# A change to a kernel

A Trainium2 kernel in raw Bass. Each change is traced through the code before it is run; then its result is given, and at the end why.

## The kernel

This version passes the check below. Parts that the changes do not touch are left out, as marked.

~~~python
from contextlib import ExitStack
import concourse.bass as bass
from concourse import mybir
F32 = mybir.dt.float32
BF16 = mybir.dt.bfloat16
I32 = mybir.dt.int32
ALU = mybir.AluOpType
ACT = mybir.ActivationFunctionType
AX = mybir.AxisListType.X
P = 128
EPS = 1e-5
NEG = -1e30
BAD_ROW = 1 << 20
class Chain:
    def __init__(self, eng, sem):
        self.eng, self.sem, self.n = eng, sem, 0
    def after(self, ins):
        ins.then_inc(self.sem, 1)
        self.n += 1
    def sync(self):
        self.eng.wait_ge(self.sem, self.n)
    def link(self, ins):
        self.after(ins)
        self.sync()
    def restart(self):
        self.sync()
        self.eng.sem_clear(self.sem)
        self.n = 0
def build(nc, d, out, sorted0, sorted1, ydram):
    B, S, C = d["L0_attn_x"].shape
    E = d["L0_ffn_router_w"].shape[0]
# ... lines 32 to 34 left out
    H, LH, HD, W, NL = 16, 8, 8, 32, 64
    T = S // P
    NT = B * T
    FC = F // P
# ... lines 39 to 41 left out
    NB = S // W
# ... lines 43 to 46 left out
    x_v = d["L0_attn_x"].rearrange("b (t p) c -> p (b t) c", p=P)
# ... lines 48 to 50 left out
    with ctx:
        def sb(name, shape, dt=F32):
            return ctx.enter_context(nc.sbuf_tensor(name, shape, dt))
        def sem(name):
            return ctx.enter_context(nc.semaphore(name))
        x_all = sb("x_all", [P, NT, C])
# ... lines 57 to 83 left out
        rwT = sb("rwT", [C, 2, E])
# ... lines 85 to 87 left out
        rb_bc = sb("rb_bc", [P, E])
# ... lines 89 to 91 left out
        bparts = sb("bparts", [1, 3, 3 * C], BF16)
# ... lines 93 to 104 left out
        lg = sb("lg", [P, NT, E])
# ... lines 106 to 115 left out
        gate = sb("gate", [P, 2, NT])
# ... lines 117 to 127 left out
        st_all = sb("st_all", [P, NT, 6])
        mean = sb("mean", [P, NT])
        nq = sb("nq", [P, NT])
        st4 = sb("st4", [P, T, 6])
        mv4 = sb("mv4", [P, T, 2])
        rstd = sb("rstd", [P, NT])
# ... lines 134 to 144 left out
        psum = ctx.enter_context(nc.psum_tensor("psum", [P, 8, 512], F32))
        s_x = sem("s_x")
# ... lines 147 to 153 left out
        s_chain = sem("s_chain")
        s_achain = sem("s_achain")
        s_tr = sem("s_tr")
        s_trc = sem("s_trc")
        s_split = sem("s_split")
        s_phase = sem("s_phase")
# ... lines 160 to 165 stand in the diff
        s_root = sem("s_root")
        s_rt = sem("s_rt")
        s_rex = sem("s_rex")
        s_rps = sem("s_rps")
        s_slot = sem("s_slot")
        s_sc = sem("s_sc")
# ... lines 172 to 174 left out
        def alone(eng):
            eng.sem_inc(s_alone, 1)
# ... lines 177 to 182 left out
        raw_r = view(2 * C, parts=E).rearrange("p (n c) -> p n c", n=2)
        raw_b = view(P, parts=E * FC)
        brow = view(3 * C, parts=1)
        bres = view(3 * C, parts=1)
        N_W = 15
        def load_list(eng, sem_, pairs):
# ... lines 189 to 196 stand in the diff
                (raw[:, 3:5, :], d["L0_attn_Wv"].rearrange("k o c -> o k c")),
                (raw[:, 5, :], d["L0_attn_Wo"]),
                (raw_r[:, 0, :], d["L0_ffn_router_w"]),
                (raw_r[:, 1, :], d["L1_ffn_gate_w"]),
                (raw_e, d["L0_ffn_expert_w"].rearrange("e o c -> o e c")),
                (raw_b, d["L1_ffn_b1"].rearrange("e (j f) -> (e j) f", f=P)),
                (lng[:, :], d["L0_attn_ln_g"].rearrange("(c o) -> c o", o=1)),
                (lnb[:, :], d["L0_attn_ln_b"].rearrange("(c o) -> c o", o=1)),
                (bo_row[:, :], d["L0_attn_bo"].rearrange("(o c) -> o c", o=1)),
                (brow[:, 0:C], d["L0_attn_bq"].rearrange("(o c) -> o c", o=1)),
# ... lines 207 to 212 stand in the diff
                v = dst.rearrange("(n p) c -> p n c", p=P)
                sp.dma_start(v, pre_row.unsqueeze(1).to_broadcast([P, dst.shape[0] // P, ROW])).then_inc(sem_, 16)
            load_list(sp, s_w2, [
                (glr[:, 0, :], d["L1_attn_gate_local_w"].rearrange("h e -> (h e)").partition_broadcast(P)),
                (glr[:, 1, :], d["L1_attn_gate_remote_w"].rearrange("h e -> (h e)").partition_broadcast(P)),
                (wq1[:, :], d["L1_attn_wq"]),
# ... lines 219 to 232 left out
        def setup_pool(g):
            ch = Chain(g, s_pool)
# ... lines 235 to 255 left out
            def keep(view, pattern, base, mult, fill=0.0, op=ALU.is_ge):
                ch.link(g.affine_select(out=view, in_=view, compare_op=op, fill=fill, base=base, pattern=pattern,
                                        channel_multiplier=mult))
# ... lines 259 to 283 left out
        def setup_pe(pe):
# ... lines 285 to 296 left out
            mm.then_inc(s_tr, 1)
            pe.wait_ge(s_trc, 1)
            pe.matmul(psum[:, 4, 0:C], lnb[:, 0:1].to_broadcast([C, P]), woT[:, :], start=True, stop=False)
            pe.wait_ge(s_split, 1)
            pe.matmul(psum[:, 4, 0:C], ones_row, bo_row[:, :], start=False, stop=True).then_inc(s_tr, 1)
        def setup_dve(v):
# ... lines 303 to 313 stand in the diff
                                     psum[:, 0, C:3 * C].rearrange("p (k c) -> p k c", k=NK),
                                     ident[:, :].unsqueeze(1).to_broadcast([P, NK, C]), ALU.add))
            ch.after(v.tensor_tensor(wvT[:, 0, :], psum[:, 0, 3 * C:4 * C], ident[:, :], ALU.add))
            ch.after(v.tensor_tensor(wvT[:, 1, :], psum[:, 1, 0:C], ident[:, :], ALU.add))
            ch.after(v.tensor_copy(rwT[:, :, :].rearrange("p a e -> p (a e)"), psum[:, 1, 2 * C:2 * C + 2 * E]))
            ch.after(v.tensor_scalar(wog[:, :], psum[:, 1, C:2 * C], lng[:, 0:1], None, ALU.mult))
# ... lines 320 to 327 left out
            ch.restart()
        def layer1_dve(v):
            ch = Chain(v, s_chain)
# ... lines 331 to 333 left out
            ch.after(v.tensor_scalar(head_m[:, :], head_m[:, :], SCORE, None, ALU.mult))
            ch.after(v.tensor_scalar(gk_m[:, :], block1[0:64, :], SCORE, None, ALU.mult))
            ch.after(v.tensor_scalar(wgk[:, :], wgk[:, :], NL / S, None, ALU.mult))
            ch.after(v.tensor_scalar(wgv[:, :], wgv[:, :], NL / S, None, ALU.mult))
            ch.after(v.tensor_scalar(wout[:, :], wout[:, :], 0.5, None, ALU.mult))
            ch.link(v.tensor_tensor(glr[:, :, :], glr[:, :, :], wq1[:, :].unsqueeze(1).to_broadcast([C, 2, C]),
                                    ALU.mult))
            ch.link(v.tensor_reduce(wg16[:, :, :], glr[:, :, :].rearrange("p a (h e) -> p a h e", e=HD), AX,
                                    ALU.add))
            ch.after(v.tensor_copy(wgate[:, :, :, :], wg16[:, :, :].unsqueeze(3).to_broadcast([C, 2, H, HD])))
            ch.restart()
        def batch(bt):
            return bt[0] + bt[1] * 2
        def two_deep(eng, stage):
            stage(eng, None, (0, 0))
            with eng.Fori(0, B // 2 - 1) as i:
                stage(eng, (0, i), (1, i))
# ... lines 351 to 428 stand in the diff
                    r = cur[0] % 2
                    k = batch(cur) + B * layer
                    pe.wait_ge(s_xn, k + 1)
                    pe.wait_ge(s_xT2, k + 1)
                    for t in range(T):
                        mm = pe.transpose(psum[:, r, t * P:(t + 1) * P], xns[r][:, t, :], ident[:, :])
# ... lines 435 to 453 stand in the diff
                    act.wait_ge(s_tp, k + 3)
                    act.wait_ge(s_lg, k + 1)
                    act.activation(xns_T[r], psum[:, r, :], ACT.Copy).then_inc(s_xT, 1)
                    act.activation(xnT_all[:, bass.ds(b * S, S)], psum[:, r, :], ACT.Copy).then_inc(s_xT2, 1)
        def bc_e(a):
            return a.unsqueeze(2).to_broadcast([P, NT, E])
# ... lines 460 to 467 stand in the diff
            v.engine_nop().then_inc(s_rt, 1)
            def first_of(dst, src, peak):
                ch.link(v.tensor_tensor(rc[:, :, :], src, bc_e(peak), ALU.is_equal))
                ch.link(v.tensor_tensor(rc[:, :, :], rc[:, :, :],
                                        desc[:, :].unsqueeze(1).to_broadcast([P, NT, E]), ALU.mult))
                ch.link(v.tensor_reduce(tie[:, :], rc[:, :, :], AX, ALU.max))
                ch.link(v.tensor_tensor(dst, rc[:, :, :], bc_e(tie[:, :]), ALU.is_equal))
            first_of(m1[:, :, :], lg[:, :, :], top[:, :])
            mask = m1
            if layer:
                ch.link(v.tensor_scalar(rd[:, :, :], m1[:, :, :], NEG, None, ALU.mult))
                ch.link(v.tensor_tensor(rd[:, :, :], rd[:, :, :], lg[:, :, :], ALU.add))
# ... lines 480 to 485 left out
            v.wait_ge(s_rex, layer + 1)
            ch.link(v.tensor_reduce(den[:, :], ex[:, :, :], AX, ALU.add))
            ch.link(v.reciprocal(gate[:, 0, :], den[:, :]))
            if layer:
                ch.link(v.tensor_tensor(rc[:, :, :], ex[:, :, :], m2[:, :, :], ALU.mult))
                ch.link(v.tensor_reduce(tie[:, :], rc[:, :, :], AX, ALU.add))
                ch.link(v.tensor_tensor(gate[:, 1, :], tie[:, :], gate[:, 0, :], ALU.mult))
            v.wait_ge(s_rps, layer + 1)
# ... lines 494 to 496 left out
            src, dst = ra, rc
            step = 1
            while step < NT:
                ch.after(v.tensor_copy(dst[:, 0:step, :], src[:, 0:step, :]))
                ch.link(v.tensor_tensor(dst[:, step:NT, :], src[:, step:NT, :], src[:, 0:NT - step, :], ALU.add))
                src, dst = dst, src
                step *= 2
            ch.link(v.tensor_copy(cnt[:, :], src[:, NT - 1, :]))
            ch.link(v.tensor_tensor(rd[:, :, :], src[:, :, :], tot, ALU.subtract))
# ... lines 506 to 508 left out
            ch.link(v.tensor_tensor(c3, cnt[:, :].unsqueeze(2).to_broadcast([P, E, NT]),
                                    big_t[:, :].unsqueeze(1).to_broadcast([P, E, NT]), ALU.is_gt))
# ... lines 511 to 519 left out
            ch.link(v.tensor_tensor(dst2[:, :], src2[:, :], cnt[:, :], ALU.subtract))
            ch.link(v.tensor_scalar(dst2[:, :], dst2[:, :], float(P), None, ALU.mult))
            ch.link(v.tensor_tensor(rd[:, :, :], rd[:, :, :], dst2[:, :].unsqueeze(1).to_broadcast([P, NT, E]),
                                    ALU.add))
            for c, m in ((0, m1), (1, m2))[:layer + 1]:
                ch.link(v.tensor_tensor(rc[:, :, :], rd[:, :, :], m[:, :, :], ALU.mult))
# ... lines 526 to 528 left out
            ch.link(v.tensor_tensor(c4, kidx[:, 0:nt].unsqueeze(2).to_broadcast([P, nt, E]),
                                    src2[:, :].unsqueeze(1).to_broadcast([P, nt, E]), ALU.is_ge))
            ch.link(v.tensor_reduce(kexp[:, 0:nt], c4, AX, ALU.add))
            ch.link(v.tensor_scalar(expert[:, layer, 0:nt], kexp[:, 0:nt], float(E - 1), None, ALU.min))
            ch.restart()
            v.engine_nop().then_inc(s_slot, 1)
        def routing_act(act, layer):
            act.wait_ge(s_rt, 3 * layer + 1)
            act.activation(ex[:, :, :], ra[:, :, :], ACT.Exp).then_inc(s_rex, 1)
        def routing_pe(pe, layer):
            pe.wait_ge(s_rt, 3 * layer + 2)
# ... lines 540 to 542 left out
        def scatter_pool(g, layer, choice, dst):
            g.wait_ge(s_slot, layer + 1)
            g.wait_ge(s_cp, B * (layer + 1) + 2)
            g.wait_ge(s_pre[layer], 16)
            for t in range(NT):
                g.indirect_dma_start(out=dst, out_offset=bass.IndirectOffsetOnAxis(ap=slot[:, choice, t:t + 1], axis=0),
# ... lines 549 to 585 left out
        (a_q, a_tqr, a_uqr, a_zqr, a_sqr, a_nsq, a_nsu, a_k, a_tkr, a_ukr, a_k2r, a_red, a_root, b_all) = (
            sem(n) for n in ("a_q a_tqr a_uqr a_zqr a_sqr a_nsq a_nsu a_k a_tkr a_ukr a_k2r a_red a_root "
# ... lines 588 to 621 left out
        def expert0(eng, grp, j):
            return eng.value_load(expert[0:1, 0, bass.ds(batch(grp) * 4 + j, 1)], min_val=0, max_val=E - 1)
        def group_pe_transposes(pe, grp):
            r = grp[0] % 2
            pe.wait_ge(g_ld[r], (uses(grp) + 1) * 16)
            alone(pe)
# ... lines 628 to 630 left out
        def group_pe_products(pe, grp):
            experts = [expert0(pe, grp, j) for j in range(4)]
            pe.wait_ge(g_xTr, batch(grp) + 1)
            alone(pe)
            pe.wait_ge(g_yr, batch(grp) + 1)
            alone(pe)
            for j in range(4):
                e = experts[j]
                pe.matmul(psum[:, 3, j * C:(j + 1) * C], g_xT[:, j * P:(j + 1) * P],
                          weT[:, bass.ds(e, 1), :].rearrange("p a f -> p (a f)"), start=True, stop=False)
                mm = pe.matmul(psum[:, 3, j * C:(j + 1) * C], ones_row,
                               eb_row[:, bass.ds(e, 1), :].rearrange("p a f -> p (a f)"), start=False, stop=True)
# ... lines 643 to 652 left out
        def group_pool(g, grp):
            r = grp[0] % 2
            g.wait_ge(g_yr, batch(grp) + 2)
            alone(g)
            for j in range(4):
                g.indirect_dma_start(out=ydram, out_offset=bass.IndirectOffsetOnAxis(
                    ap=g_x[r][:, j, C + 1:C + 2].bitcast(I32), axis=0), in_=g_y[r][:, j, :], in_offset=None,
                    bounds_check=ydram.shape[0] - 1, oob_is_err=False).then_inc(g_sc[r], 16)
        def feat_pe(pe, prev, cur):
            if cur:
                b, r = batch(cur), cur[0] % 2
                pe.wait_ge(a_ld[r], (cur[1] + (cur[0] // 2 + 1)) * 16)
                pe.wait_ge(a_uqr, b + 1)
                pe.matmul(psum[:, r, :], b3[:, 0:C], onesb[0:3, :], start=True, stop=False)
                pe.matmul(psum[:, r, :], wqT[:, :], a_xT[r], start=False, stop=True).then_inc(a_q, 1)
                pe.wait_ge(a_ukr, b + 1)
# ... lines 669 to 683 left out
        def feat_act(act, prev, cur):
            if cur:
                b, r = batch(cur), cur[0] % 2
                act.wait_ge(a_q, b + 1)
                act.wait_ge(a_zqr, b + 1)
                act.activation(a_uq[r], psum[:, r, :], ACT.Tanh, scale=0.5).then_inc(a_tqr, 1)
                act.wait_ge(a_k, b + 1)
                act.wait_ge(a_ukr, b + 1)
                act.activation(a_tk[r], keys_psum(r), ACT.Tanh, scale=0.5).then_inc(a_tkr, 1)
            if prev:
                b = batch(prev)
                act.wait_ge(a_ukr, b + 3)
                act.wait_ge(a_red, b + 1)
                act.activation(a_k2, a_uk[:, bass.ds(b * 2 * S, 2 * S)], ACT.Square, bias=1.0).then_inc(a_k2r, 1)
            if cur:
                b, r = batch(cur), cur[0] % 2
                act.wait_ge(a_uqr, b + 3)
                act.wait_ge(a_nsq, b)
                act.activation(a_sq[r], a_uq[r], ACT.Square, bias=1.0).then_inc(a_sqr, 1)
        def feat_dve(v, prev, cur):
            if cur:
                b, r = batch(cur), cur[0] % 2
                v.wait_ge(a_tqr, b + 1)
                v.scalar_tensor_tensor(out=a_uq[r], in0=a_uq[r], scalar=1.0, in1=psum[:, r, :], op0=ALU.add,
                                       op1=ALU.mult).then_inc(a_uqr, 1)
                v.wait_ge(a_uqr, b + 3)
                v.tensor_scalar(a_zqs[:, bass.ds(b * S, S)], a_uq[r], 1.0, None, ALU.add).then_inc(a_zqr, 1)
                v.wait_ge(a_tkr, b + 1)
                v.scalar_tensor_tensor(out=a_uk[:, bass.ds(b * 2 * S, 2 * S)], in0=a_tk[r], scalar=1.0,
                                       in1=keys_psum(r), op0=ALU.add, op1=ALU.mult).then_inc(a_ukr, 1)
            if prev:
                b, r = batch(prev), prev[0] % 2
                v.wait_ge(a_k2r, b + 1)
                v.tensor_reduce(a_nn[:, bass.ds(b * NN, NKN)], a_k2.rearrange("p (n e) -> p n e", e=HD), AX,
                                ALU.add).then_inc(a_red, 1)
                v.wait_ge(a_nsq, b + 2)
                v.tensor_copy(a_nn[:, bass.ds(b * NN + NKN, NQN)], psum[:, 6 + r, 0:NQN]).then_inc(a_nsu, 1)
        def roots_act(act):
            act.wait_ge(a_red, 1 + B)
            act.wait_ge(a_nsu, 2 + B)
            act.activation(a_nn, a_nn, ACT.Sqrt).then_inc(a_root, 1)
        def roots_dve(v):
# ... lines 726 to 728 left out
            v.wait_ge(a_zqr, 2 + B)
            v.wait_ge(a_sqr, B)
            v.sem_inc(b_all, 1)
        def state_pe(pe, three, two, one, grp):
# ... lines 733 to 750 left out
            if two:
                b, r = batch(two), two[0] % 2
                pe.wait_ge(b_bd, b + 1)
                alone(pe)
# ... lines 755 to 767 left out
            if one:
                b, r = batch(one), one[0] % 2
                pe.wait_ge(b_kh, b + 1)
                for k in range(NK):
                    for t in range(T):
                        mm = pe.matmul(psum[:, 0, k * NG:(k + 1) * NG], a_kh[r][:, t, k, :],
                                       xr_all[:, bass.ds(b * T + t, 1), 0:NG].rearrange("p a c -> p (a c)"),
# ... lines 775 to 777 left out
        def state_act(act, three, two, one, grp):
# ... lines 779 to 783 left out
            if three:
                b, r = batch(three), three[0] % 2
                act.wait_ge(b_rl, b + 1)
                for t in range(T):
                    ins = act.activation(a_on[:, t, :], a_o[r][:, t, :], ACT.Identity, bias=a_nb[:, t:t + 1],
                                         scale=a_rl[:, t:t + 1])
                ins.then_inc(b_on, 1)
# ... lines 791 to 803 left out
            if two:
                b = batch(two)
                act.wait_ge(b_ve, b + 1)
                act.activation(a_ve[:, :], a_ve[:, :], ACT.Sqrt).then_inc(b_sq, 1)
            group_results(act, grp)
        def state_dve(v, three, two, one, grp):
            ch = Chain(v, s_chain)
            if three:
                v.wait_ge(b_sq, batch(three) + 1)
                ch.link(v.reciprocal(a_rl[:, :], a_ve[:, :]))
                v.scalar_tensor_tensor(out=a_nb[:, :], in0=mv4[:, :, 0], scalar=-1.0, in1=a_rl[:, :], op0=ALU.mult,
                                       op1=ALU.mult).then_inc(b_rl, 1)
                v.wait_ge(b_rl, batch(three) + 1)
            if one:
                b, r = batch(one), one[0] % 2
                ch.after(v.reciprocal(a_kn[:, :], a_nn[:, bass.ds(b * NN, NKN)]))
                ch.after(v.reciprocal(a_rq[r][:, :], a_nn[:, bass.ds(b * NN + NKN, NQN)]))
            if two:
                b, r = batch(two), two[0] % 2
                v.wait_ge(b_st, b + 1)
                for k in range(NK):
                    ch.after(v.scalar_tensor_tensor(out=a_s[:, k, :], in0=bv_bc[:, k, :],
                                                    scalar=a_G[r][:, k, C:C + 1],
                                                    in1=psum[:, 2, 2 * C + k * C:2 * C + (k + 1) * C],
                                                    op0=ALU.mult, op1=ALU.add))
                ch.sync()
                ch.link(v.tensor_tensor(a_s[:, 0, :], a_s[:, 0, :], a_s[:, 1, :], ALU.mult))
                v.tensor_tensor(a_bd, a_s[:, 0, :], bmask[:, :, :].rearrange("p h e -> p (h e)"),
                                ALU.mult).then_inc(b_bd, 1)
                v.wait_ge(b_bd, b + 1)
            alone(v)
            ch.sync()
            if one:
                b, r = batch(one), one[0] % 2
                v.scalar_tensor_tensor(out=a_kh[r].rearrange("p t k (h e) -> p (t k h) e", e=HD),
                                       in0=a_uk[:, bass.ds(b * 2 * S, 2 * S)].rearrange("p (n e) -> p n e", e=HD),
                                       scalar=1.0, in1=a_kn[:, :].unsqueeze(2).to_broadcast([P, NKN, HD]),
                                       op0=ALU.add, op1=ALU.mult).then_inc(b_kh, 1)
                v.wait_ge(b_kh, b + 1)
            if two:
                b, r = batch(two), two[0] % 2
                v.wait_ge(b_out, b + 1)
                ch.link(v.tensor_tensor(a_o[r].rearrange("p t (h e) -> p (t h) e", e=HD),
                                        psum[:, 4, :].rearrange("p (h e) -> p h e", e=HD),
                                        a_rq[r][:, :].unsqueeze(2).to_broadcast([P, T * H, HD]), ALU.mult))
                for t in range(T):
                    ch.after(v.bn_stats(st4[:, t, :], a_o[r][:, t, :]))
# ... lines 851 to 854 left out
                v.tensor_scalar(a_ve[:, :], mv4[:, :, 1], EPS, None, ALU.add).then_inc(b_ve, 1)
            alone(v)
            ch.restart()
        def state_pool(g, three, two, one, grp):
            if three:
                b = batch(three)
                g.wait_ge(b_w, b + 2)
                alone(g)
                xb = x_all[:, bass.ds(b * T, T), :]
                g.tensor_tensor(xb, xb, a_w.rearrange("p (t c) -> p t c", t=T), ALU.add).then_inc(b_xu, 1)
            group_pool(g, grp)
        def states(eng, stage):
            stage(eng, None, None, (0, 0), (0, 0))
            stage(eng, None, (0, 0), (1, 0), (1, 0))
            with eng.Fori(0, B // 2 - 1) as i:
# ... lines 870 to 873 left out
        def bias_pool(g):
            g.wait_ge(s_bo, 1)
            g.wait_ge(s_phase, 6)
            with g.Fori(0, B) as b:
                xb = x_all[:, bass.ds(b * T, T), :]
                g.tensor_tensor(xb, xb, bo_bc[:, :].unsqueeze(1).to_broadcast([P, T, C]), ALU.add).then_inc(s_bo, 1)
# ... lines 880 to 890 left out
        def steps(eng, lead, lag, step):
            for k in range(-lead, RING):
                step(k, 0, k)
            with eng.Fori(1, NT1 // RING - 1) as i:
# ... lines 895 to 905 left out
        def ffn_sp(sp):
            sv = sorted1.rearrange("(n p) c -> p n c", p=P)
            def step(k, i, r):
                t = tile(k, i, r, -1)
                if t:
# ... lines 911 to 915 left out
                    sp.dma_start(f_w1[rr % 4], w1[:, bass.ds(e, 1), :].rearrange("p a f -> p (a f)")).then_inc(
                        f_w[rr % 4], 16)
                t = tile(k, i, r, 0)
                if t:
# ... lines 920 to 925 left out
                    sp.dma_start(f_x[rr], sv[:, bass.ds(n, 1), :].rearrange("p a c -> p (a c)")).then_inc(
# ... lines 927 to 957 left out
        def ffn_act(act):
            def step(k, i, r):
# ... lines 960 to 965 left out
                if t:
# ... lines 967 to 969 left out
                    for j in range(FC):
                        ins = act.activation(f_hT[rr % 4][:, j * P:(j + 1) * P],
                                             psum[:, 2 + rr % 2, j * P:(j + 1) * P], ACT.Relu,
                                             bias=b1T[:, bass.ds(e * FC + j, 1)])
                    ins.then_inc(f_hTr, 1)
# ... lines 975 to 999 left out
        def y0_loads(sp):
            for r in range(2):
                sp.wait_ge(g_sc[r], 64 * (NGR // 2))
            for b in range(B):
                if b >= 2:
                    sp.wait_ge(s_yu, b - 1)
                sp.dma_start(yl[b % 2], y_v[:, 0, b * T:(b + 1) * T, :]).then_inc(s_yl[b % 2], 16)
        start_views()
        W2 = 2 * W
        XP = W + S
# ... lines 1010 to 1074 left out
        def attn1_init(g):
            ch = Chain(g, s_pool)
# ... lines 1077 to 1099 left out
        def attn1_pe(pe, prev, cur, nxt):
# ... lines 1101 to 1131 left out
            def scores(u):
                o, rdy = begin(acc(f"S{u}", cur))
                if u < 8:
                    if u == 0:
                        pe.wait_ge(c_qr, batch(cur) + 1)
                    pe.matmul(o, selq[:, :, :].rearrange("p h q -> p (h q)"),
                              lmask[:, 0 if u == 0 else 1, :, :].rearrange("p k j -> p (k j)").unsqueeze(1)
                              .to_broadcast([P, G, 2 * W2]), start=True, stop=False, skip_group_check=True)
# ... lines 1140 to 1145 left out
                else:
# ... lines 1147 to 1150 left out
                    pe.matmul(o, selr[:, :], gmask[:, t, :].unsqueeze(1).to_broadcast([P, LH, NL]), start=True,
# ... lines 1152 to 1188 left out
            def tail(name):
                if not prev:
                    return
                if name == "remT":
                    pe.wait_ge(c_remr, batch(prev) + 1)
                    o, rdy = begin(pt_bank("remT", prev))
                    alone(pe)
# ... lines 1196 to 1228 left out
        def attn1_act(act, prev, cur, nxt):
# ... lines 1230 to 1233 left out
            def queries(heads):
                o, free = bank(acc("Q", nxt))
                for h in heads:
                    ins = act.activation(c_q[:, :, h, :], o.rearrange("p (n q) -> p n q", n=NB), ACT.Copy,
                                         scale=head_m[:, h:h + 1])
                if G - 1 in heads:
                    ins.then_inc(free, 1)
            def keys(groups):
                o, free = bank(acc("K", nxt))
                for g in groups:
                    ins = act.activation(c_kz[:, g, W:XP], o, ACT.Copy, scale=row_m[:, g:g + 1])
                if G - 1 in groups:
                    ins.then_inc(free, 1)
                    act.wait_ge(free, acc("K", nxt)[3] + 1)
                    act.sem_inc(c_qr, 1)
            def gates(name, dst):
                o, free = bank(acc(name, cur))
                act.activation(dst, o, ACT.Tanh, scale=0.5).then_inc(free, 1)
                if name == "gr":
                    act.wait_ge(free, acc("gr", cur)[3] + 1)
                    act.sem_inc(c_tr_, 1)
            def window_values(hf, bt):
                o, free = bank(acc(f"V{hf}", bt))
                ov = o.rearrange("p (j g e) -> p j g e", j=4, g=G)
                for bb in range(2):
                    row = slice(64 * bb, 64 * bb + 64)
                    ins = act.activation(c_v[row, 4 * hf:4 * hf + 4, :, bb, 0:W], ov[row, :, :, :], ACT.Copy)
                ins.then_inc(free, 1)
                act.wait_ge(free, acc(f"V{hf}", bt)[3] + 1)
                act.sem_inc(c_vr[hf], 1)
            def latent_queries():
# ... lines 1265 to 1267 left out
                act.sem_inc(c_gqr, 1)
            def latent_values():
                o, free = bank(acc("GV", cur))
                ov = o[:, 0:LAT].rearrange("p (j b e) -> p j b e", j=LH // 2, b=2)
                for bb in range(2):
                    row = slice(64 * bb, 64 * bb + 64)
                    ins = act.activation(c_gv[row, :, bb, 0:HD], ov[row, :, bb, :], ACT.Copy)
                ins.then_inc(free, 1)
                act.wait_ge(free, acc("GV", cur)[3] + 1)
                act.sem_inc(c_vr[2], 1)
            def tail():
# ... lines 1279 to 1281 left out
                act.sem_inc(c_rTr, 1)
# ... lines 1283 to 1287 left out
            for s in range(U):
# ... lines 1289 to 1292 left out
                if bt:
# ... lines 1294 to 1296 left out
                    act.sem_inc(c_pTr, 1)
# ... lines 1298 to 1320 left out
        def attn1_dve(v, prev, cur, nxt):
            ch = Chain(v, s_chain)
# ... lines 1323 to 1332 left out
            def latent_keys():
                o, free = bank(pt_bank("GK", cur))
                v.tensor_tensor(c_gk[0:LAT, :, :], o[0:LAT, 0:NL].unsqueeze(1).to_broadcast([LAT, LH, NL]),
                                gk_m[:, 0:LH].unsqueeze(2).to_broadcast([LAT, LH, NL]), ALU.mult).then_inc(free, 1)
                v.wait_ge(free, pt_bank("GK", cur)[3] + 1)
                v.sem_inc(c_gkr, 1)
            def joined():
                o, free = bank(acc("remo", prev))
                v.scalar_tensor_tensor(out=c_cb, in0=c_tr, scalar=1.0, in1=o, op0=ALU.add,
                                       op1=ALU.mult).then_inc(free, 1)
                v.wait_ge(free, acc("remo", prev)[3] + 1)
                v.tensor_tensor(c_cb, c_cb, c_lg, ALU.add).then_inc(c_cbr, 1)
            def onto_stream():
                o, free = bank(acc("out", prev))
                xb = x_all[:, bass.ds(batch(prev) * T, T), :]
                v.tensor_tensor(xb, xb, o.rearrange("p (t c) -> p t c", t=T), ALU.add).then_inc(free, 1)
            def normalise(u, bt):
# ... lines 1350 to 1354 left out
                ch.link(v.reciprocal(c_rs, ov[:, :, e]))
                if u < 8:
                    ch.link(v.tensor_tensor(c_rm, c_rs.unsqueeze(2).to_broadcast([P, 8, G]),
                                            row_m[:, :].unsqueeze(1).to_broadcast([P, 8, G]), ALU.mult))
                    v.tensor_tensor(c_z[u // 4][:, u % 4 * 2:u % 4 * 2 + 2, :, :]
                                    .rearrange("p k g (h e) -> p (k g) h e", h=G),
                                    ov[:, :, 0:W].rearrange("p n (h e) -> p n h e", h=G),
                                    c_rm.unsqueeze(3).to_broadcast([P, 8, G, HD]), ALU.mult).then_inc(c_zr, 1)
                    v.wait_ge(c_zr, batch(bt) * 8 + (u + 1))
                    v.sem_inc(ofree, 1)
                else:
                    v.tensor_tensor(c_rem[:, u - 8, :].rearrange("p (h e) -> p h e", h=LH), ov[:, :, 0:HD],
                                    c_rs.unsqueeze(2).to_broadcast([P, LH, HD]), ALU.mult).then_inc(ofree, 1)
                    v.wait_ge(ofree, o_bank(u, bt)[3] + 1)
            def gated(hf, bt):
# ... lines 1370 to 1373 left out
                v.scalar_tensor_tensor(out=c_lg[:, h2], in0=c_tl[:, h2], scalar=1.0,
                                       in1=o[:, 0:S // 2], op0=ALU.add, op1=ALU.mult).then_inc(free, 1)
# ... lines 1376 to 1378 left out
            for s in range(U):
                if cur:
# ... lines 1381 to 1385 left out
                    v.tensor_tensor(c_sx[s % 2].rearrange("p (n j) -> p n j", n=8), sv,
                                    c_mx.unsqueeze(2).to_broadcast([P, 8, W2]), ALU.subtract).then_inc(c_sxr, 1)
                    v.wait_ge(c_sxr, batch(cur) * U + (s + 1))
                    v.sem_inc(free, 1)
# ... lines 1390 to 1399 left out
                if s == 2 and prev:
                    v.sem_inc(c_remr, 1)
# ... lines 1402 to 1406 left out
            alone(v)
            ch.restart()
        def attn1(eng, stage):
            stage(eng, None, None, (0, 0))
            stage(eng, None, (0, 0), (1, 0))
            with eng.Fori(0, B // 2 - 1) as i:
# ... lines 1413 to 1428 left out
        def last_sp(sp):
# ... lines 1430 to 1437 left out
            for b in range(B):
# ... lines 1439 to 1441 left out
                sp.dma_start(out_v[:, b * T:(b + 1) * T, :], x_all[:, b * T:(b + 1) * T, :]).then_inc(s_out, 16)
            sp.wait_ge(s_out, 16 * B)
        def last_act(act):
            with act.Fori(0, B // Z) as i:
                for r in range(Z):
                    b = i * Z + r
                    act.wait_ge(z_ld[r], (i + 1) * 32)
                    for t in range(T):
                        ins = act.activation(z_y[r][:, 0, t, :], z_y[r][:, 0, t, :], ACT.Copy,
                                             scale=gate[:, 0, bass.ds(b * T + t, 1)])
                    ins.then_inc(z_s, 1)
        def last_dve(v):
            ch = Chain(v, s_chain)
            with v.Fori(0, B // Z) as i:
                for r in range(Z):
                    b = i * Z + r
                    v.wait_ge(z_ld[r], (i + 1) * 32)
                    for t in range(T):
                        n = b * T + t
                        xt = x_all[:, bass.ds(n, 1), :].rearrange("p a c -> p (a c)")
                        ch.after(v.scalar_tensor_tensor(out=xt, in0=z_y[r][:, 1, t, :],
                                                        scalar=gate[:, 1, bass.ds(n, 1)], in1=xt,
                                                        op0=ALU.mult, op1=ALU.add))
                    v.wait_ge(z_s, b + 1)
                    alone(v)
                    ch.sync()
                    xb = x_all[:, bass.ds(b * T, T), :]
                    v.tensor_tensor(xb, xb, z_y[r][:, 0, :, :], ALU.add).then_inc(z_x, 1)
                    ch.restart()
        block = ctx.enter_context(nc.Block())
        @block.sync
        def _(sp):
            setup_loads(sp)
            late_loads(sp)
            sp.wait_ge(s_split, 2)
            for k in range(3):
                sp.dma_start(b3[k:k + 1, :], bparts[:, k, :]).then_inc(s_b3, 16)
# ... lines 1479 to 1490 left out
        def _(g):
# ... lines 1492 to 1494 left out
            states(g, state_pool)
            attn1_init(g)
            scatter_pool(g, 1, 0, sorted1)
            ids1(g)
            scatter_pool(g, 1, 1, sorted1)
# ... lines 1500 to 1506 stand in the diff
            routing_act(act, 0)
            two_deep(act, feat_act)
# ... lines 1509 to 1515 stand in the diff
            act.wait_ge(c_init, 1)
            attn1(act, attn1_act)
            phase_end(act, 5)
            ffn_act(act)
# ... lines 1520 to 1535 stand in the diff
            two_deep(v, feat_dve)
            roots_dve(v)
            states(v, state_dve)
# ... lines 1539 to 1546 stand in the diff
            attn1(v, attn1_dve)
            phase_end(v, 5)
            v.wait_ge(s_w3, 48)
            ffn_dve(v)
            last_dve(v)
        @block.tensor
# ... lines 1553 to 1578 left out
def kernel(**inputs):
# ... lines 1580 to 1589 left out
    rows = shape[0] * shape[1]
    experts = inputs["L0_ffn_router_w"].shape[0]
    out = nc.dram_tensor("out_0_dram", shape, F32, kind="ExternalOutput").ap()
    sorted0 = nc.dram_tensor("sorted0", (rows + experts * P, shape[2] + 2), F32, kind="Internal").ap()
    sorted1 = nc.dram_tensor("sorted1", (2 * rows + experts * P, shape[2] + 2), F32, kind="Internal").ap()
    ydram = nc.dram_tensor("ydram", (2 * rows, shape[2]), F32, kind="Internal").ap()
# ... lines 1596 to 1598 left out
~~~

## The check

Each version is built for the chip and then run in the instruction-level simulator with its race detector on. The run must end, and the outputs must be finite and agree with the reference within bounds. A version can fail by a data race, a semaphore race, a deadlock, NaN or inf, wrong values, a read of memory that it has not written, or a refusal by the build. The simulator fills memory that was never written with NaN and refuses most reads of bytes that still belong to an earlier tile. The race detector takes semaphore waits and drains, with what follows from them, as order. Queue order serves between TensorE's matmuls and transposes, except in the row-tile case below; on another engine it does not order a compute instruction's write after an earlier compute instruction's read, whatever the distance. It also counts as data races, when nothing orders them, two engines on one PSUM bank and 32-partition quadrant, reads included; two matmuls from different row tiles of one tiling mode into one bank and quadrant; and two Pool instructions in which different Q7 cores both read or both write the same 16 partitions, the cores being counted from each operand's start partition. A wait on an engine's compute instruction covers its earlier compute instructions. Most reads of SBUF or PSUM bytes last written under another tensor's name are refused, padding included.

## Change 1, to the kernel above

~~~diff
--- before.py
+++ after.py
@@ -160,6 +160,7 @@
         s_xn = sem("s_xn")
         s_tp = sem("s_tp")
         s_xT = sem("s_xT")
+        s_lgu = sem("s_lgu")
         s_lg = sem("s_lg")
         s_cp = sem("s_cp")
         s_stat = sem("s_stat")
@@ -189,8 +190,6 @@
             for dst, src in pairs:
                 eng.dma_start(dst, src).then_inc(sem_, 16)
         def setup_loads(sp):
-            for b in range(B):
-                sp.dma_start(x_all[:, b * T:(b + 1) * T, :], x_v[:, b * T:(b + 1) * T, :]).then_inc(s_x, 16)
             load_list(sp, s_w, [
                 (raw[:, 0, :], d["L0_attn_Wq"]),
                 (raw[:, 1:3, :], d["L0_attn_Wk"].rearrange("k o c -> o k c")),
@@ -207,6 +206,8 @@
                 (brow[:, C:3 * C], d["L0_attn_bk"].rearrange("(o k) c -> o (k c)", o=1)),
                 (bv_bc[:, :, :], d["L0_attn_bv"].partition_broadcast(P)),
                 (rb_bc[:, :], d["L0_ffn_router_b"].partition_broadcast(P))])
+            for b in range(B):
+                sp.dma_start(x_all[:, b * T:(b + 1) * T, :], x_v[:, b * T:(b + 1) * T, :]).then_inc(s_x, 16)
         N_W2 = 11
         def late_loads(sp):
             def prefill(dst, sem_):
@@ -303,11 +304,6 @@
             ch = Chain(v, s_chain)
             v.memset(ones_row, 1.0).then_inc(s_split, 1)
             v.wait_ge(s_w, 16 * N_W)
-            ch.link(v.tensor_copy(bparts[:, 0, :], brow[:, :]))
-            ch.link(v.tensor_tensor(bres[:, :], brow[:, :], bparts[:, 0, :], ALU.subtract))
-            ch.link(v.tensor_copy(bparts[:, 1, :], bres[:, :]))
-            ch.link(v.tensor_tensor(bres[:, :], bres[:, :], bparts[:, 1, :], ALU.subtract))
-            v.tensor_copy(bparts[:, 2, :], bres[:, :]).then_inc(s_split, 1)
             v.wait_ge(s_tr, 1)
             ch.after(v.tensor_tensor(wqT[:, :], psum[:, 0, 0:C], ident[:, :], ALU.add))
             ch.after(v.tensor_tensor(wkT[:, :].rearrange("p (k c) -> p k c", k=NK),
@@ -351,78 +347,79 @@
                 stage(eng, (1, i), (2, i))
             stage(eng, (B - 2, 0), (B - 1, 0))
             stage(eng, (B - 1, 0), None)
+        def biases_dve(v):
+            ch = Chain(v, s_chain)
+            ch.link(v.tensor_copy(bparts[:, 0, :], brow[:, :]))
+            ch.link(v.tensor_tensor(bres[:, :], brow[:, :], bparts[:, 0, :], ALU.subtract))
+            ch.link(v.tensor_copy(bparts[:, 1, :], bres[:, :]))
+            ch.link(v.tensor_tensor(bres[:, :], bres[:, :], bparts[:, 1, :], ALU.subtract))
+            v.tensor_copy(bparts[:, 2, :], bres[:, :]).then_inc(s_split, 1)
+            v.wait_ge(s_split, 2)
+            ch.restart()
         start_views(8200)
         xns = [view(T * C).rearrange("p (t c) -> p t c", t=T) for _ in range(2)]
         xns_T = [view(T * P) for _ in range(2)]
         yl = [view(T * C).rearrange("p (t c) -> p t c", t=T) for _ in range(2)]
         s_yl = [sem(f"s_yl{r}") for r in range(2)]
         s_yu = sem("s_yu")
-        def norm_dve_stats(v, layer):
-            ch = Chain(v, s_chain)
-            with v.Fori(0, B // 2) as i:
-                for r in range(2):
-                    b = i * 2 + r
-                    t0 = b * T
-                    if layer:
-                        v.wait_ge(s_yl[r], 16 * (i + 1))
-                        for t in range(T):
-                            xt = x_all[:, bass.ds(t0 + t, 1), :].rearrange("p a c -> p (a c)")
-                            g1 = gate[:, 0, bass.ds(t0 + t, 1)]
-                            ch.after(v.scalar_tensor_tensor(out=xt, in0=yl[r][:, t, :], scalar=g1, in1=xt,
-                                                            op0=ALU.mult, op1=ALU.add))
-                        ch.sync()
-                        v.sem_inc(s_yu, 1)
-                    for t in range(T):
-                        xt = x_all[:, bass.ds(t0 + t, 1), :].rearrange("p a c -> p (a c)")
-                        ch.after(v.bn_stats(st_all[:, bass.ds(t0 + t, 1), :].rearrange("p a c -> p (a c)"), xt))
-                    ch.restart()
-            me, qe, mo, qo = (st_all[:, :, k] for k in (1, 2, 4, 5))
-            ch.after(v.tensor_tensor(mean[:, :], me, mo, ALU.add))
-            ch.after(v.tensor_tensor(rstd[:, :], me, mo, ALU.subtract))
-            ch.link(v.tensor_tensor(nq[:, :], qe, qo, ALU.add))
-            ch.link(v.tensor_tensor(rstd[:, :], rstd[:, :], rstd[:, :], ALU.mult))
-            ch.after(v.tensor_scalar(mean[:, :], mean[:, :], 0.5, None, ALU.mult))
-            ch.link(v.scalar_tensor_tensor(out=rstd[:, :], in0=rstd[:, :], scalar=C / 4.0, in1=nq[:, :],
-                                           op0=ALU.mult, op1=ALU.add))
-            v.tensor_scalar(rstd[:, :], rstd[:, :], 1.0 / C, EPS, ALU.mult, ALU.add).then_inc(s_stat, 1)
-            ch.restart()
-            v.wait_ge(s_root, layer + 1)
-            ch.link(v.reciprocal(rstd[:, :], rstd[:, :]))
-            ch.restart()
-        def norm_dve_rows(v, layer):
-            def rows(i):
-                for r in range(2):
-                    b = i * 2 + r
-                    k = B * layer + b
-                    v.wait_ge(s_tp, k + 1)
-                    v.wait_ge(s_cp, k + 1)
-                    for t in range(T):
-                        xt = x_all[:, bass.ds(b * T + t, 1), :].rearrange("p a c -> p (a c)")
-                        ins = v.tensor_scalar(xns[r][:, t, :], xt, mean[:, bass.ds(b * T + t, 1)],
-                                              rstd[:, bass.ds(b * T + t, 1)], ALU.subtract, ALU.mult)
-                    ins.then_inc(s_xn, 1)
+        s_xT2 = sem("s_xT2")
+        s_rn = sem("s_rn")
+        NP2 = B // 2
+        def norm_dve(v, layer):
+            def statistics(i):
+                ch = Chain(v, s_chain)
+                tiles = [i * 2 * T + t for t in range(2 * T)]
+                if layer:
+                    for t, n in enumerate(tiles):
+                        if t % T == 0:
+                            v.wait_ge(s_yl[t // T], 16 * (i + 1))
+                        xt = x_all[:, bass.ds(n, 1), :].rearrange("p a c -> p (a c)")
+                        ch.after(v.scalar_tensor_tensor(out=xt, in0=yl[t // T][:, t % T, :],
+                                                        scalar=gate[:, 0, bass.ds(n, 1)], in1=xt,
+                                                        op0=ALU.mult, op1=ALU.add))
+                    ch.sync()
+                    v.sem_inc(s_yu, 2)
+                for n in tiles:
+                    xt = x_all[:, bass.ds(n, 1), :].rearrange("p a c -> p (a c)")
+                    ch.after(v.bn_stats(st_all[:, bass.ds(n, 1), :].rearrange("p a c -> p (a c)"), xt))
+                ch.sync()
+                me, qe, mo, qo = (st_all[:, bass.ds(i * 2 * T, 2 * T), k] for k in (1, 2, 4, 5))
+                m, rs, q = (a[:, bass.ds(i * 2 * T, 2 * T)] for a in (mean, rstd, nq))
+                ch.after(v.tensor_tensor(m, me, mo, ALU.add))
+                ch.after(v.tensor_tensor(rs, me, mo, ALU.subtract))
+                ch.link(v.tensor_tensor(q, qe, qo, ALU.add))
+                ch.link(v.tensor_tensor(rs, rs, rs, ALU.mult))
+                ch.link(v.scalar_tensor_tensor(out=rs, in0=rs, scalar=C / 4.0, in1=q, op0=ALU.mult, op1=ALU.add))
+                v.tensor_scalar(rs, rs, 1.0 / C, EPS, ALU.mult, ALU.add).then_inc(s_stat, 1)
+                ch.restart()
+            def copies(i):
                 for r in range(2):
                     b = i * 2 + r
                     v.wait_ge(s_xn, B * layer + b + 1)
                     v.tensor_copy(xr_all[:, bass.ds(b * T, T), 0:C], xns[r]).then_inc(s_cp, 1)
-            def logits(i):
-                for r in range(2):
-                    b = i * 2 + r
-                    v.wait_ge(s_lg, B * layer + b + 3)
-                    o = lg[:, bass.ds(b * T, T), :]
-                    src = psum[:, 2 + r, 0:T * E].rearrange("p (t e) -> p t e", t=T)
-                    if layer:
-                        v.tensor_copy(o, src).then_inc(s_lgu, 1)
-                    else:
-                        v.tensor_tensor(o, src, rb_bc[:, :].unsqueeze(1).to_broadcast([P, T, E]),
-                                        ALU.add).then_inc(s_lgu, 1)
-            rows(0)
-            with v.Fori(1, B // 2) as i:
-                rows(i)
-                logits(i - 1)
-            logits(B // 2 - 1)
-        s_lgu = sem("s_lgu")
-        s_xT2 = sem("s_xT2")
+            def scales(i):
+                ch = Chain(v, s_chain)
+                m, rs = (a[:, bass.ds(i * 2 * T, 2 * T)] for a in (mean, rstd))
+                v.wait_ge(s_root, NP2 * layer + i + 1)
+                alone(v)
+                ch.link(v.reciprocal(rs, rs))
+                v.scalar_tensor_tensor(out=m, in0=m, scalar=-0.5, in1=rs, op0=ALU.mult,
+                                       op1=ALU.mult).then_inc(s_rn, 1)
+                ch.restart()
+            statistics(0)
+            scales(0)
+            with v.Fori(1, NP2) as i:
+                statistics(i)
+                copies(i - 1)
+                scales(i)
+            copies(NP2 - 1)
+            v.wait_ge(s_lg, B * (layer + 1) + 2)
+            src = psum[:, 2, 0:NT * E].rearrange("p (t e) -> p t e", t=NT)
+            if layer:
+                v.tensor_copy(lg[:, :, :], src).then_inc(s_lgu, 1)
+            else:
+                v.tensor_tensor(lg[:, :, :], src, rb_bc[:, :].unsqueeze(1).to_broadcast([P, NT, E]),
+                                ALU.add).then_inc(s_lgu, 1)
         def norm_pe(pe, layer):
             def stage(pe, prev, cur):
                 if cur:
@@ -435,19 +432,29 @@
                     mm.then_inc(s_tp, 1)
                 if prev:
                     r = prev[0] % 2
-                    k = batch(prev) + B * layer
-                    pe.wait_ge(s_xT, k + 1)
-                    pe.wait_ge(s_lgu, k + 1)
+                    b = batch(prev)
+                    pe.wait_ge(s_xT, b + (B * layer + 1))
                     for t in range(T):
-                        mm = pe.matmul(psum[:, 2 + r, t * E:(t + 1) * E], xns_T[r][:, t * P:(t + 1) * P],
-                                       rwT[:, layer, :], start=True, stop=True)
+                        mm = pe.matmul(psum[:, 2, bass.ds(b * (T * E) + t * E, E)],
+                                       xns_T[r][:, t * P:(t + 1) * P], rwT[:, layer, :], start=True, stop=True)
                     mm.then_inc(s_lg, 1)
             two_deep(pe, stage)
-        def norm_act_root(act, layer):
-            act.wait_ge(s_stat, layer + 1)
-            act.activation(rstd[:, :], rstd[:, :], ACT.Sqrt).then_inc(s_root, 1)
         def norm_act(act, layer):
-            with act.Fori(0, B // 2) as i:
+            with act.Fori(0, NP2) as i:
+                pair_ = bass.ds(i * 2 * T, 2 * T)
+                act.wait_ge(s_stat, NP2 * layer + i + 1)
+                act.activation(rstd[:, pair_], rstd[:, pair_], ACT.Sqrt).then_inc(s_root, 1)
+                act.wait_ge(s_rn, NP2 * layer + i + 1)
+                for r in range(2):
+                    b = i * 2 + r
+                    k = B * layer + b
+                    act.wait_ge(s_tp, k + 1)
+                    act.wait_ge(s_cp, k + 1)
+                    for t in range(T):
+                        n = bass.ds(b * T + t, 1)
+                        ins = act.activation(xns[r][:, t, :], x_all[:, n, :].rearrange("p a c -> p (a c)"),
+                                             ACT.Identity, bias=mean[:, n], scale=rstd[:, n])
+                    ins.then_inc(s_xn, 1)
                 for r in range(2):
                     b = i * 2 + r
                     k = B * layer + b
@@ -460,8 +467,7 @@
         def routing_dve(v, layer):
             ch = Chain(v, s_chain)
             nt = NT1 if layer else NT0
-            for r in range(2):
-                v.wait_ge(s_lgu, B * (layer + 1) + 2)
+            v.wait_ge(s_lgu, layer + 1)
             ch.link(v.tensor_reduce(top[:, :], lg[:, :, :], AX, ALU.max))
             ch.after(v.tensor_tensor(ra[:, :, :], lg[:, :, :], bc_e(top[:, :]), ALU.subtract))
             ch.sync()
@@ -1500,7 +1506,6 @@
             ffn_pool(g)
         @block.scalar
         def _(act):
-            norm_act_root(act, 0)
             phase_end(act, 1)
             norm_act(act, 0)
             phase_end(act, 2)
@@ -1509,7 +1514,6 @@
             roots_act(act)
             states(act, state_act)
             phase_end(act, 3)
-            norm_act_root(act, 1)
             norm_act(act, 1)
             phase_end(act, 4)
             routing_act(act, 1)
@@ -1520,16 +1524,16 @@
             last_act(act)
         @block.vector
         def _(v):
-            for s, n in [(s_lgu, 2), (s_tp, 2), (s_lg, 2), (s_xT2, 2), (s_cp, 2), (a_uqr, 2), (a_zqr, 2), (a_ukr, 2),
+            for s, n in [(s_tp, 2), (s_lg, 2), (s_xT2, 2), (s_cp, 2), (a_uqr, 2), (a_zqr, 2), (a_ukr, 2),
                          (a_nsu, 2), (a_nsq, 1), (a_red, 1), (b_w, 1), (b_xu, 1), (g_yr, 1)] + [
                     (q, 1) for q in c_free + c_pfree + c_ofree]:
                 v.sem_inc(s, n)
-            v.wait_ge(s_x, 16 * B)
-            norm_dve_stats(v, 0)
             setup_dve(v)
             phase_end(v, 1)
-            norm_dve_rows(v, 0)
+            v.wait_ge(s_x, 16 * B)
+            norm_dve(v, 0)
             phase_end(v, 2)
+            biases_dve(v)
             routing_dve(v, 0)
             layer1_dve(v)
             v.wait_ge(s_bo, 1 + B)
@@ -1539,8 +1543,7 @@
             phase_end(v, 3)
             v.wait_ge(s_sc, 16 * NT)
             v.wait_ge(b_xu, 1 + B)
-            norm_dve_stats(v, 1)
-            norm_dve_rows(v, 1)
+            norm_dve(v, 1)
             phase_end(v, 4)
             routing_dve(v, 1)
             v.wait_ge(c_init, 1)
~~~

### Trace

1. Hunks in order.
 - `s_lgu` is declared earlier.
 - The `x_all` loads move behind the `s_w` loads.
 - The `bparts` split leaves `setup_dve` for a new `biases_dve`, which runs after phase 2 (`brow`, `bres`, `bparts`, `s_split`).
 - `norm_dve_stats` and `norm_dve_rows` become `norm_dve`, which works in pairs of batches (`st_all`, `mean`, `rstd`, `nq`, `s_stat`, `s_root`, new `s_rn`).
 - Logits all go to PSUM bank 2 and are read once per layer.
 - ScalarE does the square root per pair and writes `xns`.
 - `routing_dve` waits `s_lgu >= layer + 1`.
 - The blocks lose `norm_act_root` and the `(s_lgu, 2)` start value.

2. Loads. The `s_w` list keeps its entries, so `16 * N_W` still fits. `setup_dve` reads no `x_all`, and `v.wait_ge(s_x, 16 * B)` now stands directly before `norm_dve(v, 0)`. ScalarE reads `x_all` only after `s_rn`, which DVE raises after that wait.

3. Arithmetic. Before: mean = 0.5(me+mo) and var = ((me-mo)^2 * C/4 + qe+qo)/C + EPS. Now `m` stays me+mo until `in0=m, scalar=-0.5, in1=rs`, giving -mean*rs. ScalarE computes scale*x + bias = (x-mean)*rs, so the result is unchanged. `rs` and `q` follow the same formula.

4. Chain inside `statistics`. `ch.after` on `m`, `ch.after` on `rs`, then `ch.link` on `q`: that link waits for all three. `rs*rs` and the fused step are linked. The final `tensor_scalar` raises `s_stat`, and `restart` waits for all chain counts before the clear. `m` is therefore complete before `scales`. `reciprocal` is linked before the op that reads `rs` and raises `s_rn`.

5. Pair counts, layer 0. For i=0 `s_stat` is 1, ScalarE waits 1 and `s_root` becomes 1. DVE waits 1, `s_rn` becomes 1 and ScalarE waits 1. At i=NP2-1 all are NP2. Layer 1 starts at NP2+1. Each semaphore has one incrementing engine.

6. `xns` reuse. ScalarE writes `xns[r]` after `s_tp >= k+1` and `s_cp >= k+1`. Both start at 2. For b=0 this needs 1. For b=2 it needs 3, met by transposes and copy of b=0. Layer 1, b=0 needs B+1 and `s_cp` stands at B+2. DVE copies after `s_xn >= b+1`, PE transposes after the same. Both readers are covered.

7. Does the new order deadlock?
 - DVE runs stats(0), scales(0), stats(1), copies(0), scales(1).
 - ScalarE, i=0: root, `xns` for b=0 and 1, then evacuation with `s_tp >= 3` and `s_lg >= 1`.
 - PE: transposes b=0 (`s_tp` 3), b=1 (4), then logits of b=0 after `s_xT >= 1`, giving `s_lg` 3.
 - ScalarE, b=1: `s_tp >= 4` and `s_lg >= 2` hold.
 - i=1: ScalarE needs `s_stat >= 2`, which stats(1) gives without waiting on `xns`. copies(0) needs `s_xn` 1 and 2, already raised. scales(1) follows.
 - Evacuation of b=2 needs `s_lg >= 3`, and that is present.
 - A middle pair repeats this. Last: copies(NP2-1), then `s_lg >= B+2`, equal to 2 plus B increments. Nothing waits in a circle.

8. Layer 1 loads of `yl`. `s_yu` goes up by 2 per pair after `ch.sync()`. SP waits b-1: b=2 needs 1 and b=3 needs 2, both met at 2; b=4 needs 3, met at 4. Batches 0 and 1 load without a wait, so stats(0) proceeds. `s_yl[r]` has one load in flight. The sync also finishes the `yl` reads and the `x_all` writes before the statistics.

9. Bank 2. The offset `b*(T*E) + t*E` fills NT*E fp32 columns. The product must not exceed 512; B and E are not printed. Each matmul has `start=True, stop=True`; the Trainium skill's page on PSUM says a first matmul clears the bits of the bank but leaves the data, so earlier logits survive. Nothing accumulates there.

10. The removed `s_lgu` wait in PE: DVE no longer reads bank 2 or 3 during the loop. Its single read follows `s_lg >= B*(layer+1)+2`, after PE's last logits write. Layer 1 writes to bank 2 follow phase 3, which `phase_end(v, 3)` separates from the `state_dve` reads. The body of `phase_end` is left out, though it also carried the earlier DVE logits read.

11. `s_lgu` now starts at 0 and rises once per layer; routing waits 1 and 2. The logits write is complete before `tensor_reduce(top...)`. No leftover start value lets it pass early.

12. Are the moved `x_all` reads on ScalarE safe against Pool? `bias_pool` waits `s_phase >= 6`, and scalar reads of layer 0 end before `phase_end(act, 2)`. PE's transposes also depend on them. In layer 1 DVE updates pair i+1 while ScalarE reads pair i, in disjoint columns of `x_all`.

13. `mean` and `rstd`: pair i+1 is written while pair i is read, again disjoint. Layer 1 rewrites them with phases 2 and 3 between. No printed line elsewhere reads `mean`.

14. Moved read of `brow`. It is a view in the scratch area, read now after phase 2. In between, `xns`, `xns_T` and `yl` start at 8200. The printed raw views are slices of 128-wide rows; whether they end below 8200 cannot be added up. `xnT_all` is written in `norm_act`, and its declaration is left out; it is not among the views printed after `start_views(8200)`. After phase 2, ScalarE waits `s_rt` and PE waits `s_rt`, both raised in `routing_dve` after `biases_dve`, which ends with `v.wait_ge(s_split, 2)`. SP waits `s_split` 2 before its `b3` copies. So feature buffers cannot overwrite `brow` first from these engines.

15. Does a later `s_split` 2 block anyone? SP stops there until phase 2 is over. Its work behind this is `b3` and further left-out lines; `late_loads` is issued before. `setup_pe` waits only `s_split >= 1`, from the memset. The PE wait on `s_b3` is left out; its printed consumer, `feat_pe`, comes after phase 2. `s_phase` 6 at the end of phase 2 fits three participants (PE, ScalarE, DVE), so SP is not likely part of that barrier.

16. Operands. ScalarE takes `[P,1]` bias and scale from SBUF, which the skill's ScalarE page allows. The register offset on a PSUM matmul output is fp32 and aligned. The only new semaphore is `s_rn`; the total cannot be formed.

17. Weighing: no printed line shows a fault. The riskiest new accesses are `brow` read after phase 2 and `xns` written on ScalarE. The latter is closed by `act.wait_ge(s_cp, k + 1)` with `act.wait_ge(s_tp, k + 1)`, the former by the 8200 start and the order before `s_rt`. Leftover risk is scratch overlap, or a left-out wait on `s_b3`. A pass is the forecast.

Verdict before the run: it passes the check (chance of passing: 77 in 100).

### Result

The version passed the check.

## Why change 1 passed

A near version failed with a semaphore race:

~~~text
SemaphoreRace: DVE (I-4014) waits for semaphore $100 s_x >= 32, which can be met by SP (I-67) (incremented it to 16), SP (I-68) (incremented it to 32) and also by SP (I-73) (incremented it to 112), SP (I-74) (incremented it to 128): on hardware the wait may pass after either.
~~~

From that version to this one:

~~~diff
--- before.py
+++ after.py
@@ -380,6 +380,4 @@
                     ch.sync()
                     v.sem_inc(s_yu, 2)
-                else:
-                    v.wait_ge(s_x, 16 * 2 * (i + 1))
                 for n in tiles:
                     xt = x_all[:, bass.ds(n, 1), :].rearrange("p a c -> p (a c)")
@@ -404,4 +402,5 @@
                 m, rs = (a[:, bass.ds(i * 2 * T, 2 * T)] for a in (mean, rstd))
                 v.wait_ge(s_root, NP2 * layer + i + 1)
+                alone(v)
                 ch.link(v.reciprocal(rs, rs))
                 v.scalar_tensor_tensor(out=m, in0=m, scalar=-0.5, in1=rs, op0=ALU.mult,
@@ -1532,4 +1531,5 @@
             setup_dve(v)
             phase_end(v, 1)
+            v.wait_ge(s_x, 16 * B)
             norm_dve(v, 0)
             phase_end(v, 2)
~~~

The easiest place to break is the arrival of `x_all`. `setup_loads` issues one DMA per batch, and all of them raise `s_x`. The message names the first two, SP (I-67) and SP (I-68), and the last two, SP (I-73) and SP (I-74), the last reaching 128; at 16 each that is eight, so B is 8.

This version waits once, `v.wait_ge(s_x, 16 * B)`, directly before `norm_dve(v, 0)`. That is the full total, so it needs every increment and every batch has landed before the first `bn_stats`.

The near version waited per pair inside `statistics`, `v.wait_ge(s_x, 16 * 2 * (i + 1))`. For i=0 that is 32. The message says I-67 and I-68 could meet it, but so could I-73 and I-74. The deciding rule is in the message and also in the Trainium skill's DMA page: with several DMAs in flight on one semaphore, a partial count does not say whose data landed.

The near version also lacked `alone(v)` in `scales`. Its message does not concern that line, and no run shown isolates it.

The ScalarE rewrite of `xns[r]` holds through `act.wait_ge(s_tp, k + 1)` and `act.wait_ge(s_cp, k + 1)`. ScalarE's first read of `x_all` follows `s_rn`, raised after the full `s_x` wait.

On a chip. No chip run of this version is shown, and a pass in the simulator leaves that open.

The trace in hindsight. The forecast was right. Step 2 names the deciding wait but never says why a partial `s_x` count would be unsafe, and step 17 ranks other accesses as riskiest.

Step 14 is false in "slices of 128-wide rows": `brow` and `bres` are `view(3 * C, parts=1)`, and with C = 128 (`psum[:, 0, 0:C]` is added to `ident[:, :]`, which is also the identity of the 128-partition transposes) that is 384 columns.

The counts in steps 5 to 8 recount correctly.

Steps 9, 10, 12, 14, 15 and 16 lean on unseen sizes, bodies or waits. The pass settles, for the simulator, that bank 2 holds the logits, that `brow` survives phase 2, and that the delayed `s_split` blocks nothing.

To carry over. When a whole-input wait is moved or split among per-batch DMAs in flight on one semaphore, check that each wait asks for the full total issued, or that every increment it does not count is ordered after the wait or after the increments it counts; otherwise a partial count names no particular transfer.
